# A change to a kernel

A Trainium2 kernel in raw Bass. Each change is traced through the code before it is run; then its result is given, and at the end why.

## The inputs

From the reference program:

~~~python
kernel_name = 'mk_prb_d1_jaxref_r8_7fc496'
~~~

The reference program's inputs, by name, type and shape:

~~~text
L0_attn_x: float32 [16, 256, 256]
L0_attn_Wq: float32 [256, 256]
L0_attn_Wkv: float32 [256, 64]
L0_attn_Wk: float32 [64, 256]
L0_attn_Wv: float32 [64, 256]
L0_attn_Wo: float32 [256, 256]
L0_ffn_gate_W_packed: int32 [2048, 128]
L0_ffn_gate_scales: float32 [2048, 8]
L0_ffn_up_W_packed: int32 [2048, 128]
L0_ffn_up_scales: float32 [2048, 8]
L0_ffn_down_W_packed: int32 [256, 1024]
L0_ffn_down_scales: float32 [256, 64]
~~~

## The kernel

This version passes the check below. Parts that the changes do not touch are left out, as marked.

~~~python
import numpy as np
import concourse.bass as bass
import concourse.mybir as mybir
from concourse.alu_op_type import AluOpType as ALU
from contextlib import ExitStack
ACT = mybir.ActivationFunctionType
F32, F16, U16, I32 = mybir.dt.float32, mybir.dt.float16, mybir.dt.uint16, mybir.dt.int32
P = 128
B, S, D = 16, 256, 256
H, HD = 16, 16
L = 64
WINDOW, PERSIST = 128, 16
MLP, BLOCK = 2048, 32
TT = S // P
KT = D // P
STEPS = 16
CHUNKS = MLP // (2 * P)
# ... lines 18 to 21 left out
UP = 256.0
DOWN = 1.0 / UP
MLP_UP = 64.0
MLP_DOWN = 1.0 / MLP_UP
# ... lines 26 to 30 left out
def head_of(step):
    group, quadrant = divmod(step, 4)
    return 8 * (group // 2) + 2 * quadrant + group % 2
# ... lines 34 to 49 stand in the diff
        def sb(name, shape, dtype=F32):
            return ctx.enter_context(nc.sbuf_tensor(name, shape, dtype))
        def bank(name):
            return ctx.enter_context(nc.psum_tensor(name, [P, 512], F32))
        def sem(name):
# ... lines 55 to 61 stand in the diff
        nm = sb("nm", [P, TT])
        ve = sb("ve", [P, TT])
        minus_half = sb("minus_half", [P, TT])
# ... lines 65 to 72 stand in the diff
        aw_lo = sb("aw_lo", [P, A_END], F16)
        lat = sb("lat", [P, S], F16)
        q_pieces = sb("q_pieces", [P, 2, 2, S], F16)
        k_pieces = sb("k_pieces", [P, 2, 2, S], F16)
        q_stack = sb("q_stack", [P, 2, H // 4, 2 * S], F16)
        k_stack = sb("k_stack", [P, 2, 2, H // 4, 2 * S], F16)
        v_pad = sb("v_pad", [P, 2, 2, TT, H, 2 * HD], F16)
# ... lines 80 to 87 left out
        o_hi = sb("o_hi", [P, 2, S], F16)
        o_lo = sb("o_lo", [P, 2, S], F16)
        chain = sb("chain", [P, 2, S])
# ... lines 91 to 97 stand in the diff
        moved = sb("moved", [P, 2, 3 * S], I32)
        value = sb("value", [P, 2, 3 * S], U16)
        wf = sb("wf", [P, 2, 2, 3 * S])
        w_hi = sb("w_hi", [P, CHUNKS, 2, 3, S], F16)
        w_lo = sb("w_lo", [P, CHUNKS, 2, 3, S], F16)
# ... lines 103 to 105 left out
        acc = bank("acc")
        sc_ps = bank("sc_ps")
        r_ps = bank("r_ps")
        o_ps = bank("o_ps")
        m0 = bank("m0")
        m1 = bank("m1")
        aw_loaded, aw_hi_done, aw_ready = [sem(f"aw_loaded{lot}") for lot in range(3)], sem("aw_hi_done"), sem("aw_ready")
        pk_loaded = [sem(f"pk_loaded{c}") for c in range(CHUNKS)]
        decode, value_ready = sem("decode"), sem("value_ready")
        w_float = [sem(f"w_float{c}") for c in range(CHUNKS)]
# ... lines 116 to 122 stand in the diff
        lat_done, lat_hi_done, lat_split = sem("lat_done"), sem("lat_hi_done"), sem("lat_split")
        q_done, q_hi_done, q_split = sem("q_done"), sem("q_hi_done"), sem("q_split")
        k_done, k_hi_done, k_split = sem("k_done"), sem("k_hi_done"), sem("k_split")
        v_done, v_hi_done, v_split = sem("v_done"), sem("v_hi_done"), sem("v_split")
        q_rows_stored, k_rows_stored = sem("q_rows_stored"), sem("k_rows_stored")
        q_loaded, k_loaded, zeroed = sem("q_loaded"), sem("k_loaded"), sem("zeroed")
        scores_done, max_done, exp_done = sem("scores_done"), sem("max_done"), sem("exp_done")
        p_hi_done, p_split = sem("p_hi_done"), sem("p_split")
        pT_loaded = [sem(f"pT_loaded{r}") for r in range(PAIRS)]
        recip_done, widened, spread_done, spread_kept = sem("recip_done"), sem("widened"), sem("spread_done"), sem("spread_kept")
        pv_done, o_normed = sem("pv_done"), sem("o_normed")
        o_hi_done, o_split, wo_done = sem("o_hi_done"), sem("o_split"), sem("wo_done")
        gu_done, sq_done, poly_done = sem("gu_done"), sem("sq_done"), sem("poly_done")
        th_done, gelu_done, inter_done = sem("th_done"), sem("gelu_done"), sem("inter_done")
        i_hi_first, i_hi_done, i_split, down_done = sem("i_hi_first"), sem("i_hi_done"), sem("i_split"), sem("down_done")
        ffn_done, out_ready, out_stored = sem("ffn_done"), sem("out_ready"), sem("out_stored")
        def pairs_moved(r, heads):
            return 16 * len(range(r, heads // 2, PAIRS))
        x_tok = x.rearrange("b (t p) d -> b p t d", p=P)
        out_tok = out.rearrange("b (t p) d -> b p t d", p=P)
        block = ctx.enter_context(nc.Block())
# ... lines 144 to 152 stand in the diff
                sp.dma_start(pk[:, c % IN_FLIGHT, :], packed[:, c, :]).then_inc(pk_loaded[c], 16)
                sp.dma_start(sc[:, c % IN_FLIGHT, :],
                             scales[:, c:c + 1, :].to_broadcast([P // 16, 16, 3 * S])).then_inc(pk_loaded[c], 16)
            def store_queries(b):
                sp.wait_ge(q_split, b + 1)
                sp.dma_start(q_dram[b % 2].rearrange("p (twice c) n -> p twice (c n)", twice=2),
                             q_pieces[:, :].rearrange("p (one c) t s -> p one (c t s)", one=1).to_broadcast([P, 2, 4 * S])).then_inc(q_rows_stored, 16)
            def store_keys(b):
                sp.wait_ge(k_split, b + 1)
                for first_row in range(2):
                    sp.dma_start(k_dram[b % 2, :, first_row:4:2], k_pieces[:, :].rearrange("p c t s -> p c (t s)")).then_inc(k_rows_stored, 16)
            def load_queries(b):
                if b > 1:
                    sp.wait_ge(scores_done, STEPS * (b - 1))
                sp.wait_ge(q_rows_stored, 16 * (b + 1))
                sp.dma_start(q_stack[:, b % 2, :, :], q_dram[b % 2].rearrange("(g o d) c n -> (o d c) g n", o=2, d=HD)).then_inc(q_loaded, 16)
            def load_keys(b):
# ... lines 170 to 173 left out
                sp.wait_ge(k_rows_stored, 32 * (b + 1))
# ... lines 175 to 177 left out
            def transpose_pair(m):
                sp.wait_ge(p_split, 2 * m + 2)
                h = 2 * m
                if h >= KEPT:
                    sp.wait_ge(pv_done, (h - KEPT) // 4 + 1)
                sp.dma_start_transpose(pT[:, h % KEPT:h % KEPT + 2, :, :].rearrange("p h c q -> p (h c) q"),
                                       p_pieces[:, m % PAIRS].rearrange("p h n -> p (h n)")).then_inc(pT_loaded[m % PAIRS], 16)
            def load_residual(b):
                if b > 0:
                    sp.wait_ge(ffn_done, b)
                sp.dma_start(x_res[:, :, :], x_tok[b]).then_inc(res_loaded, 16)
            def store_out(b):
# ... lines 190 to 235 stand in the diff
            for n in range(SLOTS):
                slot(n)
            for t in range(TT):
                sp.wait_ge(out_ready, B + t)
                sp.dma_start(out_tok[B - 1][:, t, :], o_sb[:, D * t:D * t + D]).then_inc(out_stored, 16)
            sp.wait_ge(out_stored, 16 * (B + 1))
        @block.gpsimd
        def _(pool):
            def weights_lo(c):
                pool.wait_ge(w_hi_done, c + 1)
                nc.gpsimd.tensor_tensor(w_lo[:, c].rearrange("p a m n -> p (a m n)"),
                                        wf[:, c % 2].rearrange("p a n -> p (a n)"),
                                        w_hi[:, c].rearrange("p a m n -> p (a m n)"), ALU.subtract).then_inc(w_ready, 1)
            def inverse_deviation(b):
                pool.wait_ge(stats_ready, 2 * (b + 1))
                nc.gpsimd.tensor_tensor(rstd[:, :], ve[:, :], minus_half[:, :], ALU.pow).then_inc(rstd_done, 1)
            def norm_tokens(b, t):
# ... lines 253 to 265 stand in the diff
                pool.wait_ge(p_hi_done, h + 1)
                pair = p_pieces[:, h // 2 % PAIRS, h % 2]
                nc.gpsimd.tensor_tensor(pair[:, 3 * P:], probs[:, h % 4, :], pair[:, 0:3 * P],
                                        ALU.subtract).then_inc(p_split, 1)
            def widen(b):
                pool.wait_ge(recip_done, b + 1)
                if b > 0:
                    pool.wait_ge(o_normed, b)
                nc.gpsimd.tensor_copy(spread[:, :].rearrange("p (t h d) -> p t h d", t=TT, d=HD),
                                      rrow[:, :, :].rearrange("p t (h one) -> p t h one", one=1).to_broadcast([P, TT, H, HD])).then_inc(widened, 1)
            def attention_lo(b):
                pool.wait_ge(o_hi_done, b + 1)
                if b > 0:
                    pool.wait_ge(wo_done, TT * b)
# ... lines 280 to 306 stand in the diff
            nc.gpsimd.memset(mask[:, :], 0.0).then_inc(const_step, 1)
# ... lines 308 to 315 left out
                                    channel_multiplier=-1).then_inc(const_ready, 1)
# ... lines 317 to 323 stand in the diff
        @block.scalar
        def _(act):
            def hi_piece(dst, src, scale, done):
                nc.scalar.activation(dst, src, ACT.Copy, scale=scale).then_inc(done, 1)
            def weights_hi(c):
                act.wait_ge(w_float[c], 1)
                hi_piece(w_hi[:, c].rearrange("p a m n -> p (a m n)"), wf[:, c % 2].rearrange("p a n -> p (a n)"), 1.0, w_hi_done)
            def weights_of_attention(part, loads, c0, c1):
# ... lines 332 to 339 stand in the diff
                act.wait_ge(lat_done, b + 1)
                hi_piece(lat[:, :], m0[:, 0:S], DOWN, lat_hi_done)
            def queries_hi(b):
                if b > 0:
                    act.wait_ge(q_rows_stored, 16 * b)
                act.wait_ge(q_done, b + 1)
                hi_piece(q_pieces[:, 0], m1[:, :].rearrange("p (t s) -> p t s", t=2), DOWN, q_hi_done)
            def keys_hi(b):
                if b > 0:
                    act.wait_ge(k_rows_stored, 32 * b)
                act.wait_ge(k_done, b + 1)
                hi_piece(k_pieces[:, 0], m0[:, :].rearrange("p (t s) -> p t s", t=2), DOWN, k_hi_done)
            def values_hi(b, odd):
                act.wait_ge(v_done, b + 1)
                if b == 0:
                    act.wait_ge(padded, 1)
# ... lines 356 to 359 left out
            def keep_spread(b):
                act.wait_ge(spread_done, b + 1)
                nc.scalar.activation(spread[:, :], r_ps[:, :], ACT.Copy).then_inc(spread_kept, 1)
            def attention_hi(b):
                if b > 0:
                    act.wait_ge(wo_done, TT * b)
                act.wait_ge(o_normed, b + 1)
                hi_piece(o_hi[:, :, :], o_norm[:, :].rearrange("p (t s) -> p t s", t=2), 1.0, o_hi_done)
# ... lines 368 to 382 left out
            def squares(n):
                act.wait_ge(gu_done, n + 1)
                nc.scalar.activation(chain[:, n % 2, :], gu[n % 2][:, 0:S], ACT.Square,
                                     scale=GELU_CUBE ** 0.5 * MLP_DOWN).then_inc(sq_done, 1)
            def tanhs(n):
                act.wait_ge(poly_done, n + 1)
                nc.scalar.activation(chain[:, n % 2, :], chain[:, n % 2, :], ACT.Tanh, scale=GELU_SLOPE * MLP_DOWN).then_inc(th_done, 1)
            def intermediate_hi(n):
                if n > 3:
                    act.wait_ge(down_done, n - 3)
# ... lines 393 to 418 stand in the diff
                if n < STEPS * B:
# ... lines 420 to 435 stand in the diff
            act.wait_ge(zero_ready, 1)
            for par in range(2):
                for o in range(2):
                    rows = slice(64 * (1 - o), 64 * (1 - o) + 64)
# ... lines 440 to 452 stand in the diff
        @block.vector
        def _(dve):
            def shifted(c):
# ... lines 456 to 462 left out
            def valued(c):
                if c > 0:
                    dve.wait_ge(w_float[c - 1], 1)
                dve.wait_ge(decode, c + 1)
                upper = moved[:, :, :].bitcast(U16).rearrange("p a (n two) -> p a n two", two=2)[:, :, :, 1]
                nc.vector.tensor_scalar(value[:, :, :], upper, 0x8E00, None, ALU.bitwise_and).then_inc(value_ready, 1)
            def scaled(c):
                if c > 1:
                    dve.wait_ge(w_ready, c - 1)
                dve.wait_ge(value_ready, c + 1)
                nc.vector.scalar_tensor_tensor(out=wf[:, c % 2], in0=value[:, :, :].bitcast(F16), scalar=VALUE_UP,
                                               in1=sc[:, c % IN_FLIGHT:c % IN_FLIGHT + 1, :].to_broadcast([P, 2, 3 * S]),
                                               op0=ALU.mult, op1=ALU.mult).then_inc(w_float[c], 1)
# ... lines 476 to 491 stand in the diff
                dve.wait_ge(aggr_done, b + 1)
                nc.vector.tensor_scalar(nm[:, :], mv[:, :, 0], -1.0, None, ALU.mult).then_inc(stats_ready, 1)
# ... lines 494 to 500 stand in the diff
            def queries_lo(b):
                dve.wait_ge(q_hi_done, b + 1)
                lo_piece(q_pieces[:, 1], m1[:, :].rearrange("p (t s) -> p t s", t=2), q_pieces[:, 0], DOWN, q_split)
            def keys_lo(b):
                dve.wait_ge(k_hi_done, b + 1)
                lo_piece(k_pieces[:, 1], m0[:, :].rearrange("p (t s) -> p t s", t=2), k_pieces[:, 0], DOWN, k_split)
            def values_lo(b):
# ... lines 508 to 512 left out
            def reciprocals(b):
                dve.wait_ge(exp_done, STEPS * (b + 1))
                if b > 0:
                    dve.wait_ge(widened, b)
                nc.vector.reciprocal(rrow[:, :, :], rowsum[:, b % 2, :, :]).then_inc(recip_done, 1)
            def normed(b):
                dve.wait_ge(pv_done, 4 * (b + 1))
                dve.wait_ge(spread_kept, b + 1)
                if b > 0:
# ... lines 522 to 532 stand in the diff
                if b > 0:
# ... lines 534 to 546 stand in the diff
                dve.wait_ge(ffn_done, b + 1)
                dve.wait_ge(out_stored, 16 * b)
# ... lines 549 to 555 stand in the diff
                    if h > 1:
# ... lines 557 to 572 left out
            def gated(n):
# ... lines 574 to 576 left out
                nc.vector.scalar_tensor_tensor(out=inter[:, n % 2, :], in0=chain[:, n % 2, :], scalar=0.5 * MLP_DOWN * MLP_DOWN,
                                               in1=gu[n % 2][:, S:2 * S], op0=ALU.mult, op1=ALU.mult).then_inc(inter_done, 1)
            def intermediate_hi(n):
                dve.wait_ge(down_done, n - 3)
# ... lines 581 to 597 stand in the diff
                    twice_gelu(n - 1)
                for h in heads[:1]:
# ... lines 600 to 660 stand in the diff
            add_ffn_last(B - 1)
        @block.tensor
        def _(pe):
            def product(out_, terms, begin=True, end=True, loose=False):
                for j, (w, m) in enumerate(terms):
                    op = nc.tensor.matmul(out_, w, m, start=begin and j == 0, stop=end and j == len(terms) - 1,
                                          skip_group_check=loose)
                return op
            def pieces(w, m):
# ... lines 670 to 688 stand in the diff
                if tile == 0 and b > 0:
                    pe.wait_ge(v_split, 2 * b)
                op = product(m1[:, S * tile:S * tile + S],
                             [p for t in range(KT) for p in
                              pieces(aws(A_WQ + D * t + P * tile, A_WQ + D * t + P * tile + P), xT(b, t))])
# ... lines 694 to 700 stand in the diff
                op.then_inc(k_done, 1)
            def values(b):
                pe.wait_ge(q_split, b + 1)
                for tt in range(TT):
                    op = product(m1[:, D * tt:D * tt + D], [(lat[:, P * tt:P * tt + P], w) for w in aws(A_WV, A_WO)])
                op.then_inc(v_done, 1)
            def scores(h):
# ... lines 708 to 714 left out
                cols = slice(S * t, S * t + S)
                q, k = q_stack[:, b % 2, g, cols], k_stack[:, b % 2, o, g, cols]
# ... lines 717 to 726 stand in the diff
                cols = slice(P * (i % 2), P * (i % 2) + P)
                for m in (GATE, UPW):
                    op = product(gu[i % 2][:, S * m:S * m + S],
                                 [p for t in range(KT) for p in
# ... lines 731 to 749 stand in the diff
                        c0 = S * half + P * tt
                        w0 = S * tt + P * half
                        op = nc.tensor.transpose(r_ps[:, c0:c0 + P], spread[:, w0:w0 + P], ident[:, :])
# ... lines 753 to 773 left out
            def project(b, tt):
# ... lines 775 to 779 left out
                product(r_ps[:, D * tt:D * tt + D],
                        [p for t in range(2) for p in
                         pieces((o_hi[:, t, tokens], o_lo[:, t, tokens]), aws(A_WO + D * t, A_WO + D * t + D))]).then_inc(wo_done, 1)
            def attention_of(n):
                for done in range(B):
# ... lines 785 to 787 left out
                    for part in range(4):
                        if n == START[STEPS * done + 4 * part + 3] + (4 if tail and part == 3 else 5):
                            attend(4 * done + part)
                    for tt in range(TT):
# ... lines 792 to 799 stand in the diff
                if n < STEPS * B:
# ... lines 801 to 805 left out
                if 2 <= n < STEPS * B + 2:
# ... lines 807 to 833 stand in the diff
    import numpy as _np
# ... lines 835 to 853 left out
~~~

## The check

Each version is built for the chip and then run in the instruction-level simulator with its race detector on. The run must end, and the outputs must be finite and agree with the reference within bounds. A version can fail by a data race, a semaphore race, a deadlock, NaN or inf, wrong values, a read of memory that it has not written, or a refusal by the build. The simulator fills memory that was never written with NaN and refuses most reads of bytes that still belong to an earlier tile.

## Change 1, to the kernel above

~~~diff
--- before.py
+++ after.py
@@ -34,16 +34,28 @@
 def column_of(step):
     half, slot = divmod(step, 8)
     return 8 * half + 2 * (slot % 4) + slot // 4
-LAG, LATE = 5, 3
-TWICE = (17, 21, 25, 29, 33, 241, 243, 245, 247, 249)
+STEP = [(n % 4 // 2, n // 4 * 2 + n % 2) for n in range(2 * STEPS)] + [divmod(n, STEPS) for n in range(2 * STEPS, STEPS * B)]
 SLOTS = STEPS * B + 6
-def starts():
-    return [n for n in range(LAG, STEPS * B) for _ in range(1 + (n in TWICE))][:STEPS * B]
-START = starts()
+LAG, END = 22, 248
+START = [round(LAG + h * (END - LAG) / (STEPS * B - 1)) for h in range(STEPS * B)]
+LATENT = [START[STEPS * b] - 13 for b in range(B)]
+def token_slots():
+    slots = [-2, -1]
+    for b in range(2, B):
+        n = {2: 15, 3: 33}.get(b, STEPS * (b - 2) + 9)
+        while any(abs(n - used) < 2 for l in LATENT for used in (l, l + 4)):
+            n += 1
+        slots.append(n)
+    return slots
+TOKENS = token_slots()
 def heads_of(n):
     return [h for h in range(STEPS * B) if START[h] == n]
 def last_head(b):
     return START[STEPS * b + STEPS - 1]
+def used(slots, n):
+    return sum(s < n for s in slots)
+def last_step(b):
+    return max(n for n in range(STEPS * B) if STEP[n][0] == b)
 def layer(nc, x, wq, wkv, wk, wv, wo, packed, scales, out):
     ctx = ExitStack()
     with ctx:
@@ -55,7 +67,7 @@
             return ctx.enter_context(nc.semaphore(name))
         ident = sb("ident", [P, P])
         mask = sb("mask", [P, 3 * P])
-        x_in = sb("x_in", [P, TT, D])
+        x_in = sb("x_in", [P, 2, TT, D])
         x_res = sb("x_res", [P, TT, D])
         bn = sb("bn", [P, TT, 6])
         mv = sb("mv", [P, TT, 2])
@@ -65,8 +77,8 @@
         zero = sb("zero", [P, 1])
         rstd = sb("rstd", [P, TT])
         xn = sb("xn", [P, TT, D])
-        xT_hi = sb("xT_hi", [P, 2, KT, S], F16)
-        xT_lo = sb("xT_lo", [P, 2, KT, S], F16)
+        xT_hi = sb("xT_hi", [P, 3, KT, S], F16)
+        xT_lo = sb("xT_lo", [P, 3, KT, S], F16)
         A_WQ, A_WKV, A_WK, A_WV, A_WO, A_END = 0, 512, 768, 1024, 1280, 1792
         aw = sb("aw", [P, A_END])
         aw_hi = sb("aw_hi", [P, A_END], F16)
@@ -91,7 +103,7 @@
         inter = sb("inter", [P, 2, S])
         i_hi = sb("i_hi", [P, 4, S], F16)
         i_lo = sb("i_lo", [P, 4, S], F16)
-        ffn = sb("ffn", [P, TT * D])
+        ffn = sb("ffn", [P, 2, TT * D])
         o_sb = sb("o_sb", [P, TT * D])
         pk = sb("pk", [P, IN_FLIGHT, 3 * S], I32)
         sc = sb("sc", [P, IN_FLIGHT, 3 * S])
@@ -116,7 +128,7 @@
         w_hi_done, w_ready = sem("w_hi_done"), sem("w_ready")
         const_step, const_ready = sem("const_step"), sem("const_ready")
         zero_ready, padded = sem("zero_ready"), sem("padded")
-        x_loaded, res_loaded = sem("x_loaded"), sem("res_loaded")
+        x_loaded, res_loaded = [sem("x_loaded0"), sem("x_loaded1")], sem("res_loaded")
         bn_done, aggr_done, stats_ready = sem("bn_done"), sem("aggr_done"), sem("stats_ready")
         rstd_done, xn_ready = sem("rstd_done"), sem("xn_ready")
         x_transposed, x_hi_done, x_split = sem("x_transposed"), sem("x_hi_done"), sem("x_split")
@@ -144,9 +156,9 @@
         @block.sync
         def _(sp):
             def load_tokens(b):
-                if b > 0:
-                    sp.wait_ge(xn_ready, TT * b)
-                sp.dma_start(x_in[:, :, :], x_tok[b]).then_inc(x_loaded, 16)
+                if b > 1:
+                    sp.wait_ge(xn_ready, TT * (b - 1))
+                sp.dma_start(x_in[:, b % 2, :, :], x_tok[b]).then_inc(x_loaded[b % 2], 16)
             def load_chunk(c):
                 if c >= IN_FLIGHT:
                     sp.wait_ge(w_float[c - IN_FLIGHT], 1)
@@ -190,46 +202,37 @@
                 sp.wait_ge(out_ready, b + 1)
                 sp.dma_start(out_tok[b], o_sb[:, :].rearrange("p (t d) -> p t d", t=TT)).then_inc(out_stored, 16)
             def slot(n):
-                b, i = divmod(n, STEPS)
                 for h in heads_of(n - 1):
                     if h % 2 == 1:
                         transpose_pair(h // 2)
-                if b == 0 and i in (2, 4, 6):
-                    load_chunk(i // 2 + 4)
-                if b == 0 and i == 5:
-                    load_tokens(2)
-                if b > 0 and i == 1 and b + 2 < B:
-                    load_tokens(b + 2)
-                if b < B and i == 3:
-                    load_residual(b)
-                late = LATE if b == 0 else 0
-                if b + 1 < B:
-                    if i == 8 + late:
-                        store_queries(b + 1)
-                    if i == 9 + late:
-                        store_keys(b + 1)
-                    if i == 10 + late:
-                        load_queries(b + 1)
-                    if i == 11 + late:
-                        load_keys(b + 1)
-                for done in range(B - 1):
-                    if n == last_head(done) + 13:
-                        store_out(done)
+                if n in (4, 7, 11):
+                    load_chunk({4: 5, 7: 6, 11: 7}[n])
+                for b in range(B):
+                    if b > 1 and n == max(TOKENS[b - 2], 1):
+                        load_tokens(b)
+                    if n == {0: 24, 1: 33, 2: 40}.get(b, STEPS * b + 3):
+                        load_residual(b)
+                    if n == LATENT[b] + 5:
+                        store_queries(b)
+                    if n == LATENT[b] + 6:
+                        store_keys(b)
+                    if n == LATENT[b] + 7:
+                        load_queries(b)
+                    if n == LATENT[b] + 8:
+                        load_keys(b)
+                    if b < B - 1 and n == last_head(b) + 13:
+                        store_out(b)
             load_tokens(0)
+            load_tokens(1)
+            load_chunk(1)
+            load_chunk(2)
             sp.dma_start(aw[:, A_WKV:A_WK].rearrange("p (t c n) -> p t c n", t=KT, c=2),
                          wkv.rearrange("(p t c) n -> p t c n", t=KT, c=1).to_broadcast([P, KT, 2, L])).then_inc(aw_loaded[0], 16)
             sp.dma_start(aw[:, A_WQ:A_WKV].rearrange("p (t n) -> p t n", t=KT),
                          wq.rearrange("(p t) n -> p t n", t=KT)).then_inc(aw_loaded[0], 16)
             for c0, w in ((A_WK, wk), (A_WV, wv)):
                 sp.dma_start(aw[:, c0:c0 + D], w.rearrange("(c l) n -> c l n", c=1).to_broadcast([2, L, D])).then_inc(aw_loaded[1], 16)
-            load_chunk(1)
-            load_tokens(1)
-            load_chunk(2)
             load_chunk(3)
-            store_queries(0)
-            store_keys(0)
-            load_queries(0)
-            load_keys(0)
             load_chunk(4)
             sp.dma_start(aw[:, A_WO:A_END].rearrange("p (t n) -> p t n", t=2),
                          wo.rearrange("(t p) n -> p t n", t=2)).then_inc(aw_loaded[2], 16)
@@ -253,13 +256,13 @@
                 pool.wait_ge(rstd_done, b + 1)
                 if b > 0:
                     pool.wait_ge(x_transposed, b)
-                nc.gpsimd.tensor_scalar(xn[:, t, :], x_in[:, t, :], nm[:, t:t + 1], rstd[:, t:t + 1],
+                nc.gpsimd.tensor_scalar(xn[:, t, :], x_in[:, b % 2, t, :], nm[:, t:t + 1], rstd[:, t:t + 1],
                                         ALU.add, ALU.mult).then_inc(xn_ready, 1)
             def intermediate_lo(n):
-                if n < STEPS:
+                if n < 2 * STEPS:
                     pool.wait_ge(i_hi_first, n + 1)
                 else:
-                    pool.wait_ge(i_hi_done, n - STEPS + 1)
+                    pool.wait_ge(i_hi_done, n - 2 * STEPS + 1)
                 nc.gpsimd.tensor_tensor(i_lo[:, n % 4, :], inter[:, n % 2, :], i_hi[:, n % 4, :],
                                         ALU.subtract).then_inc(i_split, 1)
             def pieces_lo(h):
@@ -280,27 +283,23 @@
                 nc.gpsimd.tensor_tensor(o_lo[:, :, :].rearrange("p t s -> p (t s)"), o_norm[:, :],
                                         o_hi[:, :, :].rearrange("p t s -> p (t s)"), ALU.subtract).then_inc(o_split, 1)
             def slot(n):
-                b, i = divmod(n, STEPS)
                 for h in heads_of(n - 1):
                     pieces_lo(h)
-                for done in range(B):
-                    if n == last_head(done) + 2:
-                        widen(done)
-                    if n == last_head(done) + (6 if done == B - 1 else 7):
-                        attention_lo(done)
+                for b in range(B):
+                    if n == last_head(b) + 2:
+                        widen(b)
+                    if n == last_head(b) + (6 if b == B - 1 else 7):
+                        attention_lo(b)
                 if 0 < n <= STEPS * B:
                     intermediate_lo(n - 1)
-                if b == 0 and i % 2 == 0 and 0 < i // 2 and i // 2 + 1 < CHUNKS:
-                    weights_lo(i // 2 + 1)
-                if b == 0 and i == 2:
-                    inverse_deviation(1)
-                    norm_tokens(1, 0)
-                if b == 0 and i == 3:
-                    norm_tokens(1, 1)
-                if b + 2 < B and i == 14:
-                    inverse_deviation(b + 2)
-                if b + 2 < B and i in (14, 15):
-                    norm_tokens(b + 2, i - 14)
+                if n % 4 == 3 and n // 4 + 2 < CHUNKS:
+                    weights_lo(n // 4 + 2)
+                for b in range(2, B):
+                    if n == TOKENS[b] - 2:
+                        inverse_deviation(b)
+                        norm_tokens(b, 0)
+                    if n == TOKENS[b] - 1:
+                        norm_tokens(b, 1)
             nc.gpsimd.memset(zero[:, :], 0.0).then_inc(zero_ready, 1)
             nc.gpsimd.memset(ident[:, :], 0.0).then_inc(const_step, 1)
             nc.gpsimd.memset(minus_half[:, :], -0.5).then_inc(const_step, 1)
@@ -317,7 +316,10 @@
             inverse_deviation(0)
             norm_tokens(0, 0)
             norm_tokens(0, 1)
-            weights_lo(0)
+            nc.gpsimd.memset(v_pad[:, :, :, :, :, :].rearrange("p c a t h d -> p (c a t h d)").bitcast(F32), 0.0).then_inc(padded, 1)
+            inverse_deviation(1)
+            norm_tokens(1, 0)
+            norm_tokens(1, 1)
             weights_lo(1)
             for n in range(SLOTS):
                 slot(n)
@@ -332,8 +334,11 @@
                 act.wait_ge(aw_loaded[part], 16 * loads)
                 hi_piece(aw_hi[:, c0:c1], aw[:, c0:c1], UP, aw_hi_done)
             def tokens_hi(b):
+                if b > 2:
+                    act.wait_ge(gu_done, last_step(b - 3) + 1)
+                    act.wait_ge(q_done, b - 2)
                 act.wait_ge(x_transposed, b + 1)
-                hi_piece(xT_hi[:, b % 2], m0[:, :].rearrange("p (t s) -> p t s", t=KT), 1.0, x_hi_done)
+                hi_piece(xT_hi[:, b % 3], m0[:, :].rearrange("p (t s) -> p t s", t=KT), 1.0, x_hi_done)
             def latent_hi(b):
                 if b > 0:
                     act.wait_ge(v_done, b)
@@ -393,26 +398,21 @@
                 act.wait_ge(inter_done, n + 1)
                 nc.scalar.activation(i_hi[:, n % 4, :], inter[:, n % 2, :], ACT.Copy).then_inc(i_hi_first, 1)
             def slot(n):
-                b, i = divmod(n, STEPS)
-                late = LATE if b == 0 else 0
-                for done in range(B):
-                    if n == last_head(done) + 4:
-                        keep_spread(done)
-                    if n == last_head(done) + (6 if done == B - 1 else 7):
-                        attention_hi(done)
-                if b + 1 < B:
-                    if i == 2 + late:
-                        tokens_hi(b + 1)
-                    if i == 4 + late:
-                        latent_hi(b + 1)
-                    if i == 7 + late:
-                        queries_hi(b + 1)
-                    if i == 8 + late:
-                        keys_hi(b + 1)
-                    if i in (14, 15):
-                        values_hi(b + 1, i - 14)
-                if n in (3, 4):
-                    values_hi(0, n - 3)
+                for b in range(B):
+                    if n == last_head(b) + 4:
+                        keep_spread(b)
+                    if n == last_head(b) + (6 if b == B - 1 else 7):
+                        attention_hi(b)
+                    if b > 1 and n == TOKENS[b] + 1:
+                        tokens_hi(b)
+                    if n == LATENT[b] + 1:
+                        latent_hi(b)
+                    if n == LATENT[b] + 4:
+                        queries_hi(b)
+                    if n == LATENT[b] + 5:
+                        keys_hi(b)
+                    if n in (LATENT[b] + 11, LATENT[b] + 12):
+                        values_hi(b, n - LATENT[b] - 11)
                 heads = heads_of(n)
                 for h in heads[:1]:
                     exponentials(h)
@@ -420,16 +420,20 @@
                     squares(n)
                 for h in heads[:1]:
                     pieces_hi(h)
-                if 0 < n <= STEPS:
+                if 0 < n <= 2 * STEPS:
                     intermediate_hi(n - 1)
                 if n < STEPS * B:
                     tanhs(n)
                 for h in heads[1:]:
                     exponentials(h)
                     pieces_hi(h)
-                if b == 0 and i % 2 == 1 and i // 2 + 2 < CHUNKS:
-                    weights_hi(i // 2 + 2)
-                if n == STEPS - 2:
+                if n % 4 == 2 and n // 4 + 2 < CHUNKS:
+                    weights_hi(n // 4 + 2)
+                if n == 4:
+                    weights_of_attention(0, 2, 0, A_WK)
+                if n == 5:
+                    weights_of_attention(1, 2, A_WK, A_WO)
+                if n == 24:
                     weights_of_attention(2, 1, A_WO, A_END)
             nc.scalar.dma_start(pk[:, 0, :], packed[:, 0, :]).then_inc(pk_loaded[0], 16)
             nc.scalar.dma_start(sc[:, 0, :], scales[:, 0:1, :].to_broadcast([P // 16, 16, 3 * S])).then_inc(pk_loaded[0], 16)
@@ -440,13 +444,9 @@
                     op = nc.scalar.activation(k_stack[rows, par, o].rearrange("p g n -> p (g n)").bitcast(F32),
                                               zero[rows, :].to_broadcast([64, H // 4 * S]), ACT.Copy)
                 op.then_inc(zeroed, 1)
-            weights_of_attention(0, 2, 0, A_WK)
             tokens_hi(0)
             weights_hi(0)
-            weights_of_attention(1, 2, A_WK, A_WO)
-            latent_hi(0)
-            queries_hi(0)
-            keys_hi(0)
+            tokens_hi(1)
             weights_hi(1)
             for n in range(SLOTS):
                 slot(n)
@@ -476,16 +476,23 @@
             def lo_piece(dst, src, hi, scale, done):
                 nc.vector.scalar_tensor_tensor(out=dst, in0=src, scalar=scale, in1=hi,
                                                op0=ALU.mult, op1=ALU.subtract).then_inc(done, 1)
+            def weights_lo(c):
+                dve.wait_ge(w_hi_done, c + 1)
+                nc.vector.tensor_tensor(w_lo[:, c].rearrange("p a m n -> p (a m n)"),
+                                        wf[:, c % 2].rearrange("p a n -> p (a n)"),
+                                        w_hi[:, c].rearrange("p a m n -> p (a m n)"), ALU.subtract).then_inc(w_ready, 1)
             def weights_of_attention(part, c0, c1):
                 dve.wait_ge(aw_hi_done, part + 1)
                 lo_piece(aw_lo[:, c0:c1], aw[:, c0:c1], aw_hi[:, c0:c1], UP, aw_ready)
             def stats(b):
-                dve.wait_ge(x_loaded, 16 * (b + 1))
+                dve.wait_ge(x_loaded[b % 2], 16 * (b // 2 + 1))
                 for t in range(TT):
-                    op = nc.vector.bn_stats(bn[:, t, :], x_in[:, t, :])
+                    op = nc.vector.bn_stats(bn[:, t, :], x_in[:, b % 2, t, :])
                 op.then_inc(bn_done, 1)
             def moments(b):
                 dve.wait_ge(bn_done, b + 1)
+                if b > 0:
+                    dve.wait_ge(xn_ready, TT * b)
                 for t in range(TT):
                     op = nc.vector.bn_aggr(mv[:, t, :], bn[:, t, :])
                 op.then_inc(aggr_done, 1)
@@ -494,7 +501,7 @@
                 nc.vector.tensor_scalar(ve[:, :], mv[:, :, 1], EPS, None, ALU.add).then_inc(stats_ready, 1)
             def tokens_lo(b):
                 dve.wait_ge(x_hi_done, b + 1)
-                lo_piece(xT_lo[:, b % 2], m0[:, :].rearrange("p (t s) -> p t s", t=KT), xT_hi[:, b % 2], 1.0, x_split)
+                lo_piece(xT_lo[:, b % 3], m0[:, :].rearrange("p (t s) -> p t s", t=KT), xT_hi[:, b % 3], 1.0, x_split)
             def latent_lo(b):
                 dve.wait_ge(lat_hi_done, b + 1)
                 lo_piece(lat[L:P, :], m0[L:P, 0:S], lat[L:P, :], DOWN, lat_split)
@@ -522,11 +529,12 @@
                     dve.wait_ge(o_split, b)
                 nc.vector.tensor_tensor(o_norm[:, :], o_ps[:, :], spread[:, :], ALU.mult).then_inc(o_normed, 1)
             def add_ffn(b):
-                dve.wait_ge(down_done, STEPS * (b + 1))
+                dve.wait_ge(down_done, last_step(b) + 1)
                 dve.wait_ge(res_loaded, 16 * (b + 1))
-                if b > 0:
-                    dve.wait_ge(out_ready, b)
-                nc.vector.scalar_tensor_tensor(out=ffn[:, :], in0=acc[:, :], scalar=MLP_DOWN,
+                if b > 1:
+                    dve.wait_ge(out_ready, b - 1)
+                sums = r_ps if b == 1 else acc
+                nc.vector.scalar_tensor_tensor(out=ffn[:, b % 2, :], in0=sums[:, :], scalar=MLP_DOWN,
                                                in1=x_res[:, :, :].rearrange("p t d -> p (t d)"),
                                                op0=ALU.mult, op1=ALU.add).then_inc(ffn_done, 1)
             def add_attention(b):
@@ -534,13 +542,13 @@
                     dve.wait_ge(out_stored, 16 * b)
                 dve.wait_ge(wo_done, TT * (b + 1))
                 dve.wait_ge(ffn_done, b + 1)
-                nc.vector.scalar_tensor_tensor(out=o_sb[:, :], in0=r_ps[:, :], scalar=DOWN, in1=ffn[:, :],
+                nc.vector.scalar_tensor_tensor(out=o_sb[:, :], in0=r_ps[:, :], scalar=DOWN, in1=ffn[:, b % 2, :],
                                                op0=ALU.mult, op1=ALU.add).then_inc(out_ready, 1)
             def add_attention_first(b):
                 dve.wait_ge(wo_done, TT * (b + 1))
                 dve.wait_ge(res_loaded, 16 * (b + 1))
-                dve.wait_ge(out_ready, b)
-                nc.vector.scalar_tensor_tensor(out=ffn[:, :], in0=r_ps[:, :], scalar=DOWN,
+                dve.wait_ge(out_ready, b - 1)
+                nc.vector.scalar_tensor_tensor(out=ffn[:, b % 2, :], in0=r_ps[:, :], scalar=DOWN,
                                                in1=x_res[:, :, :].rearrange("p t d -> p (t d)"),
                                                op0=ALU.mult, op1=ALU.add).then_inc(ffn_done, 1)
             def add_ffn_last(b):
@@ -549,7 +557,7 @@
                 dve.wait_ge(down_done, STEPS * (b + 1))
                 for t in range(TT):
                     cols = slice(D * t, D * t + D)
-                    nc.vector.scalar_tensor_tensor(out=o_sb[:, cols], in0=acc[:, cols], scalar=MLP_DOWN, in1=ffn[:, cols],
+                    nc.vector.scalar_tensor_tensor(out=o_sb[:, cols], in0=acc[:, cols], scalar=MLP_DOWN, in1=ffn[:, b % 2, cols],
                                                    op0=ALU.mult, op1=ALU.add).then_inc(out_ready, 1)
             def maximum(h, t):
                 if t == 0:
@@ -581,17 +589,18 @@
                 dve.wait_ge(inter_done, n + 1)
                 nc.vector.tensor_copy(i_hi[:, n % 4, :], inter[:, n % 2, :]).then_inc(i_hi_done, 1)
             def slot(n):
-                b, i = divmod(n, STEPS)
-                late = LATE if b == 0 else 0
                 heads = heads_of(n)
-                c = i // 2 + 2
-                if 0 < b < B and i == 2:
-                    add_ffn(b - 1)
-                if b == 0 and i % 2 == 0 and c < CHUNKS:
-                    shifted(c)
-                    valued(c)
-                if b == 0 and i % 2 == 1 and c < CHUNKS:
-                    scaled(c)
+                for b in range(B - 1):
+                    if n == {0: 32, 1: 36}.get(b, STEPS * (b + 1) + 2):
+                        add_ffn(b)
+                c = n // 4 + 2
+                if c < CHUNKS:
+                    if n % 4 == 0:
+                        shifted(c)
+                    if n % 4 == 1:
+                        valued(c)
+                    if n % 4 == 2:
+                        scaled(c)
                 for h in heads[:1]:
                     maximum(h, 0)
                 if 0 < n <= STEPS * B:
@@ -600,61 +609,56 @@
                     maximum(h, 1)
                 if 0 < n <= STEPS * B:
                     gated(n - 1)
-                for done in range(B):
-                    if n == last_head(done) + 1:
-                        reciprocals(done)
-                    if n == last_head(done) + (5 if done == B - 1 else 6):
-                        normed(done)
-                    if done < B - 1 and n == last_head(done) + 12:
-                        add_attention(done)
-                if n == last_head(B - 1) + 8:
-                    add_attention_first(B - 1)
-                if b + 1 < B:
-                    if i == 2 + late:
-                        tokens_lo(b + 1)
-                    if i == 4 + late:
-                        latent_lo(b + 1)
-                    if i == 7 + late:
-                        queries_lo(b + 1)
-                    if i == 8 + late:
-                        keys_lo(b + 1)
-                    if i == 15:
-                        values_lo(b + 1)
-                if n == 0:
-                    stats(1)
-                if n == 1:
-                    moments(1)
+                for b in range(B):
+                    if n == last_head(b) + 1:
+                        reciprocals(b)
+                    if n == last_head(b) + (5 if b == B - 1 else 6):
+                        normed(b)
+                    if b < B - 1 and n == last_head(b) + 12:
+                        add_attention(b)
+                    if b == B - 1 and n == last_head(b) + 8:
+                        add_attention_first(b)
+                    if b > 1:
+                        if n == TOKENS[b] - 4:
+                            stats(b)
+                        if n == TOKENS[b] - 3:
+                            moments(b)
+                        if n == TOKENS[b] + 1:
+                            tokens_lo(b)
+                    if n == LATENT[b] + 1:
+                        latent_lo(b)
+                    if n == LATENT[b] + 4:
+                        queries_lo(b)
+                    if n == LATENT[b] + 5:
+                        keys_lo(b)
+                    if n == LATENT[b] + 12:
+                        values_lo(b)
                 if n == 5:
-                    values_lo(0)
-                if n == STEPS - 1:
+                    weights_of_attention(0, 0, A_WK)
+                if n == 6:
+                    weights_of_attention(1, A_WK, A_WO)
+                if n == 25:
                     weights_of_attention(2, A_WO, A_END)
-                if b + 2 < B:
-                    if i == 12:
-                        stats(b + 2)
-                    if i == 13:
-                        moments(b + 2)
-                if STEPS < n <= STEPS * B:
+                if 2 * STEPS < n <= STEPS * B:
                     intermediate_hi(n - 1)
                 if n < STEPS * B:
                     polynomial(n)
                 for h in heads[1:]:
                     maximum(h, 0)
                     maximum(h, 1)
-            nc.vector.memset(v_pad[:, :, :, :, :, :].rearrange("p c a t h d -> p (c a t h d)").bitcast(F32), 0.0).then_inc(padded, 1)
             stats(0)
             moments(0)
             shifted(0)
             valued(0)
-            weights_of_attention(0, 0, A_WK)
             scaled(0)
+            stats(1)
+            moments(1)
             tokens_lo(0)
+            weights_lo(0)
             shifted(1)
             valued(1)
-            latent_lo(0)
-            weights_of_attention(1, A_WK, A_WO)
-            queries_lo(0)
+            tokens_lo(1)
             scaled(1)
-            keys_lo(0)
             dve.wait_ge(const_ready, 4)
             for n in range(SLOTS):
                 slot(n)
@@ -670,19 +674,25 @@
                 (wh, wl), (mh, ml) = w, m
                 return [(wh, mh), (wh, ml), (wl, mh)]
             def xT(b, t):
-                return xT_hi[:, b % 2, t, :], xT_lo[:, b % 2, t, :]
+                return xT_hi[:, b % 3, t, :], xT_lo[:, b % 3, t, :]
             def aws(c0, c1):
                 return aw_hi[:, c0:c1], aw_lo[:, c0:c1]
+            def m0_free(n, tokens_before):
+                for done, uses in ((x_split, used(TOKENS, tokens_before)), (lat_split, used(LATENT, n)),
+                                   (k_split, used(LATENT, n - 4))):
+                    if uses > 0:
+                        pe.wait_ge(done, uses)
             def transpose_tokens(b):
                 pe.wait_ge(xn_ready, TT * (b + 1))
-                if b > 0:
-                    pe.wait_ge(k_split, b)
+                m0_free(TOKENS[b], TOKENS[b])
                 for t in range(KT):
                     for tt in range(TT):
                         op = nc.tensor.transpose(m0[:, S * t + P * tt:S * t + P * tt + P], xn[:, tt, t:D:KT], ident[:, :])
                 op.then_inc(x_transposed, 1)
             def latent(b):
-                pe.wait_ge(x_split, b + 1)
+                if b == 0:
+                    pe.wait_ge(aw_ready, 1)
+                m0_free(LATENT[b], LATENT[b] + 1)
                 product(m0[:, 0:S], [p for t in range(KT) for p in
                                      pieces(aws(A_WKV + P * t, A_WKV + P * t + P), xT(b, t))]).then_inc(lat_done, 1)
             def queries(b, tile):
@@ -694,7 +704,9 @@
                 if tile == 1:
                     op.then_inc(q_done, 1)
             def keys(b):
-                pe.wait_ge(lat_split, b + 1)
+                if b == 0:
+                    pe.wait_ge(aw_ready, 2)
+                m0_free(LATENT[b] + 4, LATENT[b] + 5)
                 for tile in range(2):
                     c0 = A_WK + P * tile
                     op = product(m0[:, S * tile:S * tile + S], [(w, lat[:, :]) for w in aws(c0, c0 + P)])
@@ -717,10 +729,10 @@
                 product(sc_ps[:, 0:P], [(q[:, 0:P], k[:, 0:P])])
                 product(sc_ps[:, P:3 * P], [(q[:, P:S], k[:, 0:S])]).then_inc(scores_done, 1)
             def gate_up(n):
-                b, i = divmod(n, STEPS)
+                b, i = STEP[n]
                 if i == 0:
                     pe.wait_ge(x_split, b + 1)
-                if b == 0:
+                if b < 2:
                     pe.wait_ge(w_ready, i // 2 + 1)
                 if n > 1:
                     pe.wait_ge(inter_done, n - 1)
@@ -731,19 +743,22 @@
                                   pieces((w_hi[:, i // 2, t, m, cols], w_lo[:, i // 2, t, m, cols]), xT(b, t))])
                 op.then_inc(gu_done, 1)
             def down(n):
-                b, i = divmod(n, STEPS)
-                if i == 0 and b > 0:
-                    pe.wait_ge(ffn_done, b)
+                b, i = STEP[n]
+                if i == 0 and b > 1:
+                    pe.wait_ge(ffn_done, 1 if b == 2 else b)
                 pe.wait_ge(i_split, n + 1)
+                sums = r_ps if b == 1 else acc
                 w = w_hi[:, i // 2, i % 2, DOWNW, :], w_lo[:, i // 2, i % 2, DOWNW, :]
                 for tt in range(TT):
-                    hidden = i_hi[:, i % 4, P * tt:P * tt + P], i_lo[:, i % 4, P * tt:P * tt + P]
-                    op = product(acc[:, D * tt:D * tt + D], pieces(hidden, w), begin=i == 0 and tt == 0,
+                    hidden = i_hi[:, n % 4, P * tt:P * tt + P], i_lo[:, n % 4, P * tt:P * tt + P]
+                    op = product(sums[:, D * tt:D * tt + D], pieces(hidden, w), begin=i == 0 and tt == 0,
                                  end=i == STEPS - 1, loose=True)
                 op.then_inc(down_done, 1)
             def spread_sums(b):
                 pe.wait_ge(widened, b + 1)
-                if b > 0:
+                if b == 0:
+                    pe.wait_ge(ffn_done, 2)
+                else:
                     pe.wait_ge(out_ready, b)
                 for half in range(2):
                     for tt in range(TT):
@@ -792,8 +807,6 @@
                         if n == last_head(done) + (7 if tail else 10 + tt):
                             project(done, tt)
             def slot(n):
-                b, i = divmod(n, STEPS)
-                late = LATE if b == 0 else 0
                 heads = heads_of(n)
                 for h in heads[:1]:
                     scores(h)
@@ -807,27 +820,20 @@
                     down(n - 2)
                 if n < STEPS * B:
                     attention_of(n)
-                if n == 2:
-                    values(0)
-                if b + 1 < B:
-                    if i == 1 + late:
-                        transpose_tokens(b + 1)
-                    if i == 3 + late:
-                        latent(b + 1)
-                    if i in (5 + late, 6 + late):
-                        queries(b + 1, i - 5 - late)
-                    if i == 7 + late:
-                        keys(b + 1)
-                    if i == 13:
-                        values(b + 1)
+                for b in range(B):
+                    if b > 1 and n == TOKENS[b]:
+                        transpose_tokens(b)
+                    if n == LATENT[b]:
+                        latent(b)
+                    if n in (LATENT[b] + 2, LATENT[b] + 3):
+                        queries(b, n - LATENT[b] - 2)
+                    if n == LATENT[b] + 4:
+                        keys(b)
+                    if n == LATENT[b] + 10:
+                        values(b)
             pe.wait_ge(const_ready, 1)
             transpose_tokens(0)
-            pe.wait_ge(aw_ready, 1)
-            latent(0)
-            queries(0, 0)
-            queries(0, 1)
-            pe.wait_ge(aw_ready, 2)
-            keys(0)
+            transpose_tokens(1)
             for n in range(SLOTS):
                 slot(n)
 def kernel(**inputs):
~~~

### Trace

**Step 1. The diff, in order.**
- Schedule: new `STEP`, `START`, `LATENT`, `TOKENS`, `used`, `last_step`. `LAG` is 22 and `SLOTS` stays 262.
- Buffers: `x_in` x2, `xT_hi`/`xT_lo` x3, `ffn` x2. `x_loaded` is split in two.
- SP: token loads, chunk loads, residual loads and the q/k stores and loads move.
- Pool: `inverse_deviation(1)` and `norm_tokens(1,·)` move to the prologue. The `v_pad` memset comes from DVE. `weights_lo(0)` leaves.
- ACT: `tokens_hi` gains two waits, attention weights move to slots 4, 5, 24, and `intermediate_hi` covers n<32.
- DVE: takes `weights_lo(0)`. `moments` waits on `xn_ready`, and `add_ffn` uses `r_ps` for b=1.
- PE: `m0_free`, `gate_up`/`down` by `STEP`, `spread_sums(0)` waits `ffn_done` 2.

**Step 2. Numbers.** START[16b] is 22, 36, 50, 65, 79, 93, 107, 121, 135, 150, 164, 178, 192, 206, 221, 235, and START[255]=248. LATENT is 9, 23, 37, 52, 66, 80, 94, 108, 122, 137, 151, 165, 179, 193, 208, 222. TOKENS is -2, -1, 15, 33, 43, 58, 73, 89, 105, 124, 139, 153, 171, 185, 201, 217. `STEP` gives 0:(0,0), 1:(0,1), 2:(1,0), 3:(1,1), 4:(0,2), 29:(0,15), 31:(1,15), 32:(2,0). A slot holds at most two heads.

**Step 3. Prologue: is there a cycle?** DVE `moments(1)` waits `xn_ready` 2, given by Pool `norm_tokens(0,·)`, which needs only `stats_ready` 2. Pool `norm_tokens(1,·)` waits for `x_transposed` 1 from PE. PE `transpose_tokens(1)` waits `xn_ready` 4 and `x_split` 1, which follows ACT `tokens_hi(0)` and DVE `tokens_lo(0)`. ACT `weights_hi(0)` needs `w_float[0]`, set before DVE stalls. DVE `tokens_lo(1)` needs ACT `tokens_hi(1)`, and ACT `weights_hi(1)` then needs `scaled(1)`. The chain is acyclic.

**Step 4. Statistics buffers.** Could `moments(1)` overwrite `nm`, `ve` or `mv` early? Its `xn_ready, TT * b` wait means Pool finished both norms of the previous batch, so `nm`, `ve` and `rstd` are free. `load_tokens(2)` and `load_tokens(3)` both run in SP slot 1, waiting `xn_ready` 2 and 4, which free `x_in[0]` and `x_in[1]`. The two counters reach 32 only through the second load of each parity.

**Step 5. `w_ready` from two engines.** DVE posts it for chunk 0, Pool for the rest. Can Pool's chunk 1 satisfy `gate_up(0)`'s wait for 1 first? Pool waits `w_hi_done` 2, which needs `w_float[1]`, posted by DVE `scaled(1)`. That follows `weights_lo(0)` in the DVE queue. The Trainium skill's engine pages call the VectorE queue strict FIFO; but the pipeline flush is no data-visibility fence. The read here is on another engine, behind the completion increment of the later instruction. `stats` already signals two `bn_stats` through the last one's increment. The two posts are ordered, although this is the least comfortable semaphore of the change.

**Step 6. Chunks.** For c≥2, `scaled(c)` is at slot 4(c-2)+2, ACT hi at its end, Pool lo at 4(c-2)+3, and first use at slot 4c. Chunk 7: 22, 22, 23, use at 28. `scaled(3)` at 6 wants `w_ready` 2; `scaled(4)` at 10 wants 3, from Pool slot 3. Loads 5, 6, 7 sit at SP slots 4, 7, 11. `IN_FLIGHT` is left out; with 3, their waits are met by DVE slots 2, 6, 10.

**Step 7. `xT` ring of three.** `tokens_hi(3)` in slot 34 waits `gu_done` 30 and `q_done` 1. `tokens_hi(4)` in slot 44 waits 32 and 2. `tokens_hi(15)` in slot 218 waits 208 and 13, from slots 207 and 182. All PE readers of the old batch are covered, and `tokens_lo` follows `x_hi_done`.

**Step 8. Bank `m0`.** Each `m0_free` must name all earlier users. For `latent(2)` at 37: `x_split` 4, `lat_split` 2, `k_split` 2. `keys(2)` at 41: 4, 3, 2. `transpose_tokens(4)` at 43: `x_split` 4, `lat_split` 3, `k_split` 3. For `TOKENS[9]`=124, between 122 and 126, the counts are 9, 9 and 8. Spacing of at least two puts each split a slot before the next PE use. `latent(0)` waits `x_split` 2 and `aw_ready` 1, and `keys(0)` waits `aw_ready` 2.

**Step 9. `r_ps` as an accumulator.** Batch 1 runs `down` in slots 4 to 33. `begin` is true only for i==0, tt==0. Per the Trainium skill's PSUM page, that first matmul clears the bank's bits, so the second half overwrites at first and adds afterwards. `acc` is another bank. `add_ffn(1)` in slot 36 waits `down_done` 32 and reads `r_ps`; `spread_sums(0)` waits `ffn_done` 2. last_head(0) is 35, so no earlier user needs the bank. `down(32)` writes `acc` after `ffn_done` 1, from slot 32.

**Step 10. `ffn`, residual, output.** `add_ffn(2)` at 50 wants `out_ready` 1, from slot 47. `add_ffn(14)` is at 242, before `add_attention(14)` at 246. `load_residual(1)` at 33 and `(2)` at 40 follow `ffn_done` 1 and 2. `add_attention_first(15)` at 256 waits `out_ready` 14, freeing `ffn[1]`; projection was issued at 255. The final count 16·17 matches 15 stores plus 2.

**Step 11. `i_hi`.** Writers use n%4, and `down` now reads `n % 4`; `i % 4` would have been wrong for batch 1. `i_hi_first` covers 0..31 and `i_hi_done` starts at 32, with Pool waiting n-31. Reuse waits `down_done` n-3.

**Step 12. Queries, values, `v_pad`.** Queries 0 store at 14 and load at 16; keys at 15 and 17; first scores at 22. `store_queries(2)` follows PE `queries(2)` in slots 39 and 40, itself after `scores(0)` consumed the first DRAM load. `values(0)` is at 19, ACT at 20 and 21 after `padded`, and attend at 30. The remaining `v_pad` waits are left out and unchanged.

**Step 13. Two heads in a slot below 32.** ACT does `intermediate_hi`, `tanhs`, then the second head; DVE does `gated`, `polynomial`, then the second maxima. The orders agree.

**Step 14. Space.** Growth is 6 KiB per partition. The printed buffers come to about 155,200 bytes; `IN_FLIGHT`, `PAIRS` and `KEPT` are left out, so the total cannot be formed. With 3, 4 and 8 it is about 208,900 of about 212,800. Some build risk remains.

**Step 15. Weighing.** No fault follows from the printed lines. The riskiest new access is batch 1's sum in `r_ps`, closed by `pe.wait_ge(ffn_done, 2)`. The shared `w_ready` and the space total are the residual doubts. The forecast is a pass.

Verdict before the run: it passes the check (chance of passing: 82 in 100).

### Result

The version passed the check. It also gave the right result on a Trainium2 chip.

## Why change 1 passed

A near version failed with a semaphore race:

~~~text
SemaphoreRace: DVE (I-5343) waits for semaphore $129 x_loaded >= 16, which can be met by SP (I-52) (incremented it to 16) and also by SP (I-53) (incremented it to 32): on hardware the wait may pass after either.
~~~

From that version to this one:

~~~diff
--- before.py
+++ after.py
@@ -129,5 +129,5 @@
         const_step, const_ready = sem("const_step"), sem("const_ready")
         zero_ready, padded = sem("zero_ready"), sem("padded")
-        x_loaded, res_loaded = sem("x_loaded"), sem("res_loaded")
+        x_loaded, res_loaded = [sem("x_loaded0"), sem("x_loaded1")], sem("res_loaded")
         bn_done, aggr_done, stats_ready = sem("bn_done"), sem("aggr_done"), sem("stats_ready")
         rstd_done, xn_ready = sem("rstd_done"), sem("xn_ready")
@@ -159,5 +159,5 @@
                 if b > 1:
                     sp.wait_ge(xn_ready, TT * (b - 1))
-                sp.dma_start(x_in[:, b % 2, :, :], x_tok[b]).then_inc(x_loaded, 16)
+                sp.dma_start(x_in[:, b % 2, :, :], x_tok[b]).then_inc(x_loaded[b % 2], 16)
             def load_chunk(c):
                 if c >= IN_FLIGHT:
@@ -486,5 +486,5 @@
                 lo_piece(aw_lo[:, c0:c1], aw[:, c0:c1], aw_hi[:, c0:c1], UP, aw_ready)
             def stats(b):
-                dve.wait_ge(x_loaded, 16 * (b + 1))
+                dve.wait_ge(x_loaded[b % 2], 16 * (b // 2 + 1))
                 for t in range(TT):
                     op = nc.vector.bn_stats(bn[:, t, :], x_in[:, b % 2, t, :])
~~~

The version holds most delicately at the two token loads. SP now issues `load_tokens(0)` and `load_tokens(1)` back to back, because the guard became `if b > 1`. The old kernel had one `x_in` and one `x_loaded`, but its second load first waited for `xn_ready` 2, which comes after `stats(0)`, so only one load was in flight.

In the near version both loads incremented one `x_loaded`. The message says a DVE wait for `>= 16` can be met by SP I-52 or I-53. These are likely loads 0 and 1, and the wait is likely that of `stats(0)`. The message supplies the checker's rule: a wait must not be satisfiable by different unordered increments. The Trainium skill's DMA page gives the hardware reason: a DMA's increment of 16 is the sum of engines finishing independently, so two DMAs in flight on one semaphore can mix their counts. It asks for one semaphore per in-flight slot.

Here `then_inc(x_loaded[b % 2], 16)` and `dve.wait_ge(x_loaded[b % 2], 16 * (b // 2 + 1))` give each half of `x_in` its own count. Within a parity, load 2 waits for `xn_ready` 2 and load 3 for `xn_ready` 4, each after the earlier load's statistics and norms. The simulator and the chip both passed this version; the near version on a chip is not run.

The trace in hindsight. Step 4 decided it, with the two waits on `xn_ready` and the remark that each counter reaches 32 only through the second load of its parity. It did not spell out that loads 0 and 1 are now in flight together, which is why one counter would fail.

The slot lists, the `m0_free` counts, the 6 KiB growth and the printed buffers (155,236 bytes) recount correctly. Step 14's total near 208,900 and step 6's "With 3" rest on guessed constants; steps 12 and 14 admit left-out lines. The result settles that the buffers fit, that `w_ready` from two engines is accepted, and that batch 1's sum in `r_ps` is sound.

To carry over. When a change double-buffers a DMA destination and drops the wait between two loads, check that every load that a wait on their semaphore does not count is ordered after that wait or after the loads that it counts, for instance by a semaphore for each buffer half, and that reuse of each half is ordered behind the earlier load's reader.
